# A change to a kernel

A Trainium2 kernel in raw Bass. Each change is traced through the code before it is run; then its result is given, and at the end why.

## The inputs

From the reference program:

~~~python
kernel_name = 'mk_gnn_preln_d4_gnn_r32_c1ab6c'
~~~

The reference program's inputs, by name, type and shape:

~~~text
x: float32 [3125, 128]
src: int32 [103125]
dst: int32 [103125]
edge_type_8: int32 [103125]
L0_gnn_W_root: float32 [128, 128]
L0_gnn_W_rel: float32 [128, 128]
L0_gnn_b_rel: float32 [128]
L0_gnn_gamma: float32 [128]
L0_gnn_beta: float32 [128]
L1_gnn_W_self0: float32 [128, 128]
L1_gnn_W_neigh0: float32 [128, 128]
L1_gnn_b0: float32 [128]
L1_gnn_W_self1: float32 [128, 128]
L1_gnn_W_neigh1: float32 [128, 128]
L1_gnn_b1: float32 [128]
L2_gnn_W_src: float32 [128, 128]
L2_gnn_b_src: float32 [128]
L2_gnn_W_dst: float32 [128, 128]
L2_gnn_b_dst: float32 [128]
L2_gnn_att: float32 [8, 16]
L2_gnn_bias_out: float32 [128]
L2_gnn_ln_gamma: float32 [128]
L2_gnn_ln_beta: float32 [128]
L3_gnn_w1: float32 [8, 128, 128]
L3_gnn_sl1: float32 [128, 128]
L3_gnn_b1: float32 [128]
L3_gnn_w2: float32 [8, 128, 128]
L3_gnn_sl2: float32 [128, 128]
L3_gnn_b2: float32 [128]
~~~

## The kernel

This version passes the check below. Parts that the changes do not touch are left out, as marked.

~~~python
from contextlib import ExitStack
import concourse.bass as bass
from concourse import mybir
F32 = mybir.dt.float32
I32 = mybir.dt.int32
ALU = mybir.AluOpType
ACT = mybir.ActivationFunctionType
AX = mybir.AxisListType
ENG = mybir.EngineType
P = 128
N = 3125
E = 103125
NT = -(-N // P)
NP = NT * P
LAST = N - (NT - 1) * P
ET = -(-E // P)
U = 13
IT = ET // U
BATCHES = ((0, 3), (3, 7), (7, 10), (10, U))
SPAN = ((0, 7), (7, U))
W = 4096 + P
R = 8
HEADS = 8
HD = P // HEADS
NCH = 8
CH = NP // NCH
EPS = 1e-5
BIG = 1e30
LEAD = 4
assert ET % U == 0 and ET * P >= E and CH * 4 <= 2048
class Lane:
    def __init__(self, eng, sem):
        self.eng, self.sem, self.n = eng, sem, 0
    def after(self, *marks):
        if self.n:
            self.eng.wait_ge(self.sem, self.n)
        for sem, n in marks:
            self.eng.wait_ge(sem, n)
        return self.eng
    def need(self, *marks):
        for sem, n in marks:
            self.eng.wait_ge(sem, n)
        return self.eng
    def did(self, ins):
        ins.then_inc(self.sem, 1)
        self.n += 1
        return (self.sem, self.n)
    def now(self):
        return (self.sem, self.n)
class Dma:
    def __init__(self, sem):
        self.sem, self.n = sem, 0
    def did(self, ins):
        ins.then_inc(self.sem, 16)
        self.n += 16
        return (self.sem, self.n)
    def now(self):
        return (self.sem, self.n)
def build(nc, a, out):
    with ExitStack() as ctx:
        def sem(name):
            return ctx.enter_context(nc.semaphore(name))
        def sb(name, shape, dt=F32):
            return ctx.enter_context(nc.sbuf_tensor(name, shape, dt))
        V = Lane(nc.vector, sem("s_dve"))
        A = Lane(nc.scalar, sem("s_act"))
        T = Lane(nc.tensor, sem("s_pe"))
        G = Lane(nc.gpsimd, sem("s_pool"))
        hot_n, mm_n, add_n = sem("s_onehot"), sem("s_product"), sem("s_added")
        tr_n, trc_n, rl_n, lk_n = sem("s_hotT"), sem("s_hotT_copied"), sem("s_relu"), sem("s_leaky")
        lg_n, lgc_n = sem("s_logits"), sem("s_logits_copied")
        s_row = [sem(f"s_row{k}") for k in range(U)]
        s_win = [sem(f"s_win{k}") for k in range(U)]
        s_save = [sem(f"s_save{g}") for g in range(len(BATCHES))]
        s_lgout = sem("s_logits_out")
        s_lp = [sem("s_probA"), sem("s_probB")]
        s_xe = [sem("s_rowsA"), sem("s_rowsB")]
        msg_n, pb_n = sem("s_msg"), sem("s_pbc")
        cnt = {}
        START = 16
        for s in (s_lgout, *s_save, *s_row, *s_win, *s_lp, *s_xe):
            cnt[s] = 0
        for s in (hot_n, mm_n, add_n, tr_n, trc_n, rl_n, lk_n, lg_n, lgc_n, msg_n, pb_n):
            nc.vector.sem_inc(s, START)
            cnt[s] = START
        X = sb("X", [P, NT, P])
        H = sb("H", [P, NT, P])
        HT = sb("HT", [P, NP])
        B1 = sb("B1", [P, NT, P])
        B1T = B1[:, :, :].rearrange("p t d -> p (t d)")
        invdeg = sb("invdeg", [P, NP])
        acc = sb("acc", [P, 2, W])
        buffers = sb("edge_buffers", [P, 4, U, P])
        rows = buffers[:, 0]
        hot = buffers[:, 1]
        win = buffers[:, 2]
        pbc = buffers[:, 3]
        hotT = pbc
        srcs = sb("srcs", [P, ET + U], I32)
        relidx = sb("relidx", [P, ET + U], I32)
        rel = sb("rel", [P, ET + U])
        d0 = sb("d0", [P, ET + U + 1], I32)
        d0row = sb("d0row", [1, IT + 1, 16], I32)
        iota_i = sb("iota_i", [P, P], I32)
        iota = sb("iota", [P, P])
        ident = sb("ident", [P, P])
        ones = sb("ones", [P, P])
        Wt = {n: sb("w_" + n, [P, P]) for n in ("L0_rel", "L0_root", "L1_s0", "L1_n0", "L1_s1", "L1_n1",
                                                "L3_sl1", "L3_sl2")}
        wrel = sb("wrel", [P, R, P])
        bcol = {n: sb("c_" + n, [P, 1]) for n in ("L0_b_rel", "L0_gamma", "L0_beta", "L2_att")}
        bfull = {n: sb("f_" + n, [P, P]) for n in ("L1_b0", "L1_b1", "L3_b1", "L3_b2", "L2_bias_out",
                                                   "L2_ln_gamma", "L2_ln_beta")}
        w_sd = sb("w_sd", [P, 2 * P])
        b_sd = sb("b_sd", [P, 2 * P])
        attm = sb("attm", [P, HEADS])
        st = {n: sb("st_" + n, [P, NT]) for n in ("sum", "mean", "var", "sd", "rstd")}
        st["sd8"] = sb("st_rden", [P, NT, HEADS])
        bn = {n: sb("bn_" + n, [P, 1]) for n in ("sum", "mean", "ss", "var", "sd", "rstd", "scale")}
        rl = sb("rl", [P, 3, P])
        lk = sb("lk", [P, 3, P])
        lgs = sb("lgs", [P, U * HEADS])
        prob = sb("prob", [P, U, HEADS])
        lg = sb("lg", [P, ET, HEADS])
        fst = sb("fst", [P, ET])
        lst = sb("lst", [P, ET])
        dstr = {n: sb("dstr_" + n, [P, ET], I32) for n in ("own", "prev", "next")}
        car = sb("car", [P, 2 * HEADS])
        cs = sb("cs", [HEADS, 4, P])
        pb = [ctx.enter_context(nc.psum_tensor(f"bank{i}", [P, 512], F32)) for i in range(8)]
        stage = [b[:, 0:R, :] for b in (rows, hot, win, pbc)]
        def dram(name, shape):
            return nc.dram_tensor(name, shape, F32, kind="Internal").ap()
        tabs = [dram(f"tab{i}", [NP, P]) for i in range(3)]
        xs_t, xd_t = dram("xs_t", [NP, P]), dram("xd_t", [W, P])
        rel_t = dram("rel_t", [R * NP, P])
        xs_e = dram("xs_e", [IT, P, U, P])
        lg_e = dram("lg_e", [ET * P, HEADS])
        pr_e = dram("pr_e", [ET * P, HEADS])
        s_in = Dma(sem("s_in"))
        s_x = Dma(sem("s_x"))
        s_par = Dma(sem("s_par"))
        mz = V.did(V.after().memset(X[:, NT - 1, :], 0.0))
        mz2 = V.did(V.after().memset(srcs[:, ET:ET + U], 0))
        V.did(V.after().memset(rel[:, ET:ET + U], 0.0))
        V.did(V.after().memset(relidx[:, ET:ET + U], 0))
        d0z = V.did(V.after().memset(d0[:, ET:ET + U + 1], 0))
        onz = V.did(V.after().memset(ones[:, :], 1.0))
        nc.sync.wait_ge(*mz)
        s_x.did(nc.sync.dma_start(X[:, 0:NT - 1, :], a["x"][0:(NT - 1) * P, :].rearrange("(t p) d -> p t d", p=P)))
        s_x.did(nc.sync.dma_start(X[0:LAST, NT - 1, :], a["x"][(NT - 1) * P:N, :]))
        typ = B1T[:, 0:ET].bitcast(I32)
        dcol = B1T[:, ET:2 * ET].bitcast(I32)
        nc.sync.wait_ge(*d0z)
        s_in.did(nc.sync.dma_start(srcs[:, 0:ET], a["src_col"]))
        s_in.did(nc.sync.dma_start(typ, a["type_col"]))
        s_in.did(nc.sync.dma_start(dcol, a["dst_col"]))
# ... lines 158 to 161 left out
               "L1_s1": a["L1_gnn_W_self1"], "L1_n1": a["L1_gnn_W_neigh1"]}
        wraw = {n: win[:, j, :] for j, n in enumerate(raw)}
        for n, src in raw.items():
            s_par.did(nc.sync.dma_start(wraw[n], src))
        for dst, k in ((Wt["L0_rel"], "L0_gnn_W_rel"), (Wt["L0_root"], "L0_gnn_W_root"),
                       (w_sd[:, 0:P], "L2_gnn_W_src"), (w_sd[:, P:2 * P], "L2_gnn_W_dst"),
                       (Wt["L3_sl1"], "L3_gnn_sl1"), (Wt["L3_sl2"], "L3_gnn_sl2")):
            s_par.did(nc.sync.dma_start(dst[:, :], a[k]))
        s_par.did(nc.sync.dma_start(wrel[:, :, :], a["L3_gnn_w1"].rearrange("r d e -> d r e")))
        for n, k in (("L0_b_rel", "L0_gnn_b_rel"), ("L0_gamma", "L0_gnn_gamma"), ("L0_beta", "L0_gnn_beta")):
            s_par.did(nc.sync.dma_start(bcol[n][:, :], a[k].rearrange("(d a) -> d a", a=1)))
        s_par.did(nc.sync.dma_start(bcol["L2_att"][:, :], a["L2_gnn_att"].rearrange("h (c a) -> (h c) a", a=1)))
        for dst, k in ((bfull["L1_b0"], "L1_gnn_b0"), (bfull["L1_b1"], "L1_gnn_b1"),
                       (bfull["L3_b1"], "L3_gnn_b1"), (bfull["L3_b2"], "L3_gnn_b2"),
                       (b_sd[:, 0:P], "L2_gnn_b_src"), (b_sd[:, P:2 * P], "L2_gnn_b_dst"),
                       (bfull["L2_bias_out"], "L2_gnn_bias_out"), (bfull["L2_ln_gamma"], "L2_gnn_ln_gamma"),
                       (bfull["L2_ln_beta"], "L2_gnn_ln_beta")):
            s_par.did(nc.sync.dma_start(dst[:, :], a[k].rearrange("(a d) -> a d", a=1).to_broadcast([P, P])))
        G.did(G.after().memset(ident[:, :], 0.0))
        idn = G.did(G.after().affine_select(out=ident[:, :], in_=ident[:, :], compare_op=ALU.not_equal, fill=1.0,
                                            base=0, pattern=[[-1, P]], channel_multiplier=1))
        io = G.did(G.after().iota(iota_i[:, :], pattern=[[1, P]], base=0, channel_multiplier=0))
        G.did(G.after().memset(attm[:, :], 1.0))
        G.did(G.after().affine_select(out=attm[:, :], in_=attm[:, :], compare_op=ALU.is_ge, fill=0.0,
                                      base=0, pattern=[[-HD, HEADS]], channel_multiplier=1))
        am = G.did(G.after().affine_select(out=attm[:, :], in_=attm[:, :], compare_op=ALU.is_ge, fill=0.0,
                                           base=HD - 1, pattern=[[HD, HEADS]], channel_multiplier=-1))
        V.did(V.after(io).tensor_copy(iota[:, :], iota_i[:, :]))
        V.did(V.after(s_in.now()).scalar_tensor_tensor(out=relidx[:, 0:ET], in0=typ, scalar=float(NP),
                                                       in1=srcs[:, 0:ET], op0=ALU.mult, op1=ALU.add))
        tabled = V.did(V.after().tensor_tensor(rel[:, 0:ET], dcol, d0[:, 0:ET], ALU.subtract))
        V.did(V.after().tensor_copy(d0row[0:1, :, 0:U], d0[0:1, 0:ET + U].rearrange("p (i k) -> p i k", k=U)))
        tabled = V.now()
        V.did(V.after(am, s_par.now()).tensor_scalar(attm[:, :], attm[:, :], bcol["L2_att"][:, 0:1], None, ALU.mult))
        V.did(V.after().tensor_tensor(fst[:, :], dstr["own"][:, :], dstr["prev"][:, :], ALU.not_equal))
        V.did(V.after().tensor_tensor(lst[:, :], dstr["own"][:, :], dstr["next"][:, :], ALU.not_equal))
        T.need(idn, s_par.now())
        for j, n in enumerate(raw):
            tw = T.did(nc.tensor.transpose(pb[4][:, j * P:(j + 1) * P], wraw[n], ident[:, :]))
        A.need(tw)
        for j, n in enumerate(raw):
            A.did(nc.scalar.activation(Wt[n][:, :], pb[4][:, j * P:(j + 1) * P], ACT.Copy))
        wt_ready = A.now()
        last_evac = {b: wt_ready for b in (4, 5, 6, 7)}
        rot = [0]
        def groups(per_bank=4):
            for g in range(0, NT, per_bank):
                b = 4 + rot[0] % 4
                rot[0] += 1
                yield b, list(range(g, min(g + per_bank, NT)))
        def turn(src_tiles, evac, *marks):
            T.need(*marks)
            for b, tiles in groups():
                T.need(last_evac[b])
                for j, t in enumerate(tiles):
                    m = T.did(nc.tensor.transpose(pb[b][:, j * P:(j + 1) * P], src_tiles(t), ident[:, :]))
                last_evac[b] = evac(pb[b][:, 0:len(tiles) * P], tiles, m)
        def product(terms, evac, *marks, per_bank=4):
            T.need(*marks)
            for b, tiles in groups(per_bank):
                T.need(last_evac[b])
                w = 512 // per_bank
                for j, t in enumerate(tiles):
                    for n, (lhs, rhs) in enumerate(terms):
                        m = nc.tensor.matmul(pb[b][:, j * w:(j + 1) * w], lhs[:, t * P:(t + 1) * P], rhs,
                                             start=(n == 0), stop=(n == len(terms) - 1))
                    m = T.did(m)
                last_evac[b] = evac(pb[b][:, 0:len(tiles) * w], tiles, m)
        def tiles_of(arr, tiles):
            return arr[:, tiles[0]:tiles[-1] + 1, :].rearrange("p t d -> p (t d)")
        def cols_of(arr, tiles):
            return arr[:, tiles[0] * P:(tiles[-1] + 1) * P]
        def to(dst, view, func=ACT.Copy):
            def evac(ps, tiles, m):
                A.need(m)
                return A.did(nc.scalar.activation(view(dst, tiles), ps, func))
            return evac
        def add_to_x(ps, tiles, m):
            V.after(m)
            xv = tiles_of(X, tiles)
            return V.did(nc.vector.tensor_tensor(xv, xv, ps, ALU.add))
        def plus_row(dst, row, then=None):
            def evac(ps, tiles, m):
                V.after(m)
                w = row.shape[1]
                rb = row[:, :].unsqueeze(1).to_broadcast([P, len(tiles), w])
                m = V.did(nc.vector.tensor_tensor(dst[:, tiles[0]:tiles[-1] + 1, :],
                                                  ps.rearrange("p (t d) -> p t d", d=w), rb, ALU.add))
                return then(tiles, m) if then else m
            return evac
        def plus_own(ps, tiles, m):
            V.after(m)
            m = V.did(nc.vector.tensor_tensor(tiles_of(H, tiles), ps, tiles_of(B1, tiles), ALU.add))
            A.did(A.after(m).activation(tiles_of(H, tiles), tiles_of(H, tiles), ACT.Relu))
            return m
        def bc(col):
            return col.unsqueeze(2).to_broadcast([P, NT, P])
        def normalise(src, dst):
            V.did(V.after().tensor_reduce(st["sum"][:, :], src[:, :, :], AX.X, ALU.add))
            V.did(V.after().tensor_scalar(st["mean"][:, :], st["sum"][:, :], 1.0 / P, None, ALU.mult))
            m = V.did(V.after().tensor_tensor(dst[:, :, :], src[:, :, :], bc(st["mean"][:, :]), ALU.subtract))
            m = A.did(A.after(m).activation(B1[:, :, :], dst[:, :, :], ACT.Square))
            V.did(V.after(m).tensor_reduce(st["var"][:, :], B1[:, :, :], AX.X, ALU.add))
            m = V.did(V.after().tensor_scalar(st["var"][:, :], st["var"][:, :], 1.0 / P, EPS, ALU.mult, ALU.add))
            m = A.did(A.after(m).activation(st["sd"][:, :], st["var"][:, :], ACT.Sqrt))
            return V.did(V.after(m).reciprocal(st["rstd"][:, :], st["sd"][:, :]))
        def pre_norm():
            normalise(X, H)
            return V.did(V.after().scalar_tensor_tensor(out=H[:, :, :], in0=H[:, :, :], scalar=0.0,
                                                        in1=bc(st["rstd"][:, :]), op0=ALU.max, op1=ALU.mult))
        s_tab = Dma(sem("s_tab"))
        def write_table(tab, src, mark):
            nc.sync.wait_ge(*mark)
            return s_tab.did(nc.sync.dma_start(tab.rearrange("(t p) d -> p t d", p=P), src[:, :, :]))
        def batch_of(k):
            return next(b for b, (lo, hi) in enumerate(BATCHES) if lo <= k < hi)
        def one_hot(k, col):
            return nc.vector.tensor_scalar(hot[:, k, :], iota[:, :], rel[:, bass.ds(col, 1)], None, ALU.is_equal)
        def first_hots():
            for k in range(LEAD):
                one_hot(k, k).then_inc(hot_n, 1)
        def clear_acc(n):
            ins = V.after().memset(acc[:, 0:n, 0:NP + P], 0.0)
            ins.then_inc(add_n, 1)
            cnt[add_n] += 1
        def first_nodes(eng, tile):
            row = d0row[0:1, tile // U, 0:U]
            return nc.values_load_multi_w_load_instructions(row, engines=(eng,), min_val=0, max_val=N)[1]
        def add_window(k, i, first, base, mmbase, n):
            nc.vector.wait_ge(mm_n, mmbase + i * U + (k + 1))
            nc.vector.wait_ge(add_n, base + i * U + k)
            av = acc[:, 0:n, bass.ds(first, P)]
            pv = pb[k % 4][:, 0:n * P].rearrange("p (a w) -> p a w", a=n)
            nc.vector.tensor_tensor(av, av, pv, ALU.add).then_inc(add_n, 1)
        def bank_free(k, i, base):
            nc.tensor.wait_ge(add_n, base + i * U + (k - 3 if k else 0))
        def gather_rows(table, index):
            for t in range(ET):
                k = t % U
                if t >= U:
                    nc.gpsimd.wait_ge(mm_n, cnt[mm_n] + t - U + 1)
                nc.gpsimd.indirect_dma_start(
                    rows[:, k, :], None, table[:, :],
                    bass.IndirectOffsetOnAxis(ap=index[:, t:t + 1], axis=0)).then_inc(s_row[k], 16)
        def edge_sum(table, index, ready, with_degree=False, beside=None):
            n = 2 if with_degree else 1
            clear_acc(n)
            nc.gpsimd.wait_ge(*tabled)
            nc.gpsimd.wait_ge(*ready)
            nc.gpsimd.wait_ge(mm_n, cnt[mm_n])
            gather_rows(table, index)
            V.after()
            first_hots()
            if beside:
                beside()
            base = {s: cnt[s] for s in (hot_n, mm_n, add_n, *s_row)}
            for i in range(IT):
                first = first_nodes(ENG.DVE, i * U)
                for k in range(U):
                    nc.tensor.wait_ge(hot_n, base[hot_n] + i * U + (k + 1))
                    bank_free(k, i, base[add_n])
                    nc.tensor.wait_ge(s_row[k], base[s_row[k]] + i * 16 + 16)
                    m = nc.tensor.matmul(pb[k % 4][:, 0:P], rows[:, k, :], hot[:, k, :], start=True, stop=True)
                    if with_degree:
                        m = nc.tensor.matmul(pb[k % 4][:, P:2 * P], ones[:, :], hot[:, k, :], start=True, stop=True)
                    m.then_inc(mm_n, 1)
                    one_hot((k + LEAD) % U, i * U + (k + LEAD)).then_inc(hot_n, 1)
                    add_window(k, i, first[k], base[add_n], base[mm_n], n)
            cnt[hot_n] += ET + LEAD
            cnt[mm_n] += ET
            cnt[add_n] += ET
            for s in s_row:
                cnt[s] += 16 * IT
            V.need((add_n, cnt[add_n]), (hot_n, cnt[hot_n]))
            return (add_n, cnt[add_n])
        AT = acc[:, 0, 0:NP]
        DG = acc[:, 1, 0:NP]
        V.need(s_x.now())
        h = pre_norm()
        tab = write_table(tabs[0], H, h)
        turn(lambda t: H[:, t, :], to(HT, cols_of), h)
        summed = edge_sum(tabs[0], srcs, tab, with_degree=True)
        for c in range(NCH):
            b = 4 + c % 4
            T.need(last_evac[b], A.now(), summed)
# ... lines 347 to 354 left out
        V.did(V.after().tensor_scalar(bn["mean"][:, :], bn["sum"][:, :], 1.0 / N, None, ALU.mult))
        m = V.did(V.after().tensor_scalar(B1T[:, :], B1T[:, :], bn["mean"][:, 0:1], None, ALU.subtract))
# ... lines 357 to 360 left out
        V.did(V.after(m).reciprocal(bn["rstd"][:, :], bn["sd"][:, :]))
        m = V.did(V.after().tensor_tensor(bn["scale"][:, :], bn["rstd"][:, :], bcol["L0_gamma"][:, :], ALU.mult))
        m = A.did(A.after(m).activation(HT[:, :], B1T[:, :], ACT.Relu, bias=bcol["L0_beta"][:, 0:1],
                                        scale=bn["scale"][:, 0:1]))
        turn(lambda t: HT[:, t * P:(t + 1) * P], add_to_x, m)
        h = pre_norm()
        A.need(T.now())
        tab = write_table(tabs[1], H, h)
        turn(lambda t: H[:, t, :], to(HT, cols_of), h)
        def own1():
            product([(HT, Wt["L1_s0"][:, :])], plus_row(B1, bfull["L1_b0"]), A.now())
            V.did(V.after().tensor_scalar(invdeg[:, :], DG, 1.0, None, ALU.max))
            V.did(V.after().reciprocal(invdeg[:, :], invdeg[:, :]))
        edge_sum(tabs[1], srcs, tab, beside=own1)
        m = V.did(V.after().tensor_tensor(AT, AT, invdeg[:, :], ALU.mult))
        V.need(tab)
        product([(AT, Wt["L1_n0"][:, :])], plus_own, m)
        tab = write_table(tabs[2], H, A.now())
        A.need(T.now())
        turn(lambda t: H[:, t, :], to(HT, cols_of), A.now())
        V.need(T.now())
        def own2():
            product([(HT, Wt["L1_s1"][:, :])], add_to_x, A.now())
            V.did(V.after().tensor_tensor(X[:, :, :], X[:, :, :],
                                          bfull["L1_b1"][:, :].unsqueeze(1).to_broadcast([P, NT, P]), ALU.add))
        edge_sum(tabs[2], srcs, tab, beside=own2)
        m = V.did(V.after().tensor_tensor(AT, AT, invdeg[:, :], ALU.mult))
        product([(AT, Wt["L1_n1"][:, :])], add_to_x, m)
        V.need(tab)
        h = pre_norm()
        A.need(T.now())
        turn(lambda t: H[:, t, :], to(HT, cols_of), h)
        both = acc[:, :, :].rearrange("p a w -> p (a w)")[:, 0:NT * 2 * P].rearrange("p (t d) -> p t d", d=2 * P)
        V.need(T.now())
        product([(HT, w_sd[:, :])], plus_row(both, b_sd), A.now(), per_bank=2)
        nc.sync.wait_ge(*V.now())
        s_tab.did(nc.sync.dma_start(xs_t.rearrange("(t p) d -> p t d", p=P), both[:, :, 0:P]))
        t2 = s_tab.did(nc.sync.dma_start(xd_t[0:NP, :].rearrange("(t p) d -> p t d", p=P), both[:, :, P:2 * P]))
        for q, s in enumerate((*s_save, s_lgout)):
            lo, hi = q * P // (len(s_save) + 1), (q + 1) * P // (len(s_save) + 1)
            nc.sync.dma_start(xd_t[NP + lo:NP + hi, :], ones[lo:hi, :]).then_inc(s, 16)
            cnt[s] += 16
            nc.sync.wait_ge(s, cnt[s])
        tab = s_tab.now()
        TS = [k % 2 for k in range(U - 1)] + [2]
        TB = [(0, 1, 5)[s] for s in TS]
        EB = [(2, 3, 6)[s] for s in TS]
        def load_window(k, tile):
            first = nc.sync.value_load(d0[0:1, bass.ds(tile, 1)], min_val=0, max_val=N)
            return nc.sync.dma_start(win[:, k, :], xd_t[bass.ds(first, P), :])
        nc.gpsimd.wait_ge(*tab)
        nc.sync.wait_ge(*tab)
        nc.sync.wait_ge(mm_n, cnt[mm_n])
        nc.gpsimd.wait_ge(mm_n, cnt[mm_n])
        nc.tensor.wait_ge(*A.now())
        with nc.allow_non_contiguous_dma(reason="window rows"):
            for k in range(U):
                load_window(k, k).then_inc(s_win[k], 16)
                cnt[s_win[k]] += 16
        V.after()
        first_hots()
        V.did(V.after(T.now()).tensor_tensor(H[:, :, :], H[:, :, :],
                                             bfull["L2_bias_out"][:, :].unsqueeze(1).to_broadcast([P, NT, P]), ALU.add))
        base = dict(cnt)
        A.after()
        def turn_hot(k):
            nc.tensor.transpose(pb[TB[k]][:, 0:P], hot[:, k, :], ident[:, :]).then_inc(tr_n, 1)
        def copy_hot(k):
            nc.scalar.activation(hotT[:, k, :], pb[TB[k]][:, 0:P], ACT.Copy).then_inc(trc_n, 1)
        for k in (0, 1):
            nc.tensor.wait_ge(hot_n, base[hot_n] + k + 1)
            turn_hot(k)
        nc.scalar.wait_ge(tr_n, base[tr_n] + 1)
        copy_hot(0)
        for t in range(ET):
            k = t % U
            b = batch_of(k)
            if t >= U and k == BATCHES[b][0]:
                nc.gpsimd.wait_ge(s_save[b], cnt[s_save[b]] + (t // U) * 16)
            nc.gpsimd.indirect_dma_start(
                rows[:, k, :], None, xs_t[:, :],
                bass.IndirectOffsetOnAxis(ap=srcs[:, t:t + 1], axis=0)).then_inc(s_row[k], 16)
        for i in range(IT):
            n0 = i * U
            first = first_nodes(ENG.SP, n0 + U)
            for lo, hi in BATCHES:
                nc.sync.wait_ge(mm_n, base[mm_n] + n0 + hi)
                for k in range(lo, hi):
                    nc.sync.dma_start(win[:, k, :], xd_t[bass.ds(first[k], P), :]).then_inc(s_win[k], 16)
            nc.sync.wait_ge(lgc_n, base[lgc_n] + i + 1)
            nc.sync.dma_start(lg_e.rearrange("(t p) h -> p t h", p=P)[:, bass.ds(n0, U), :],
                              lgs[:, :].rearrange("p (k h) -> p k h", k=U)).then_inc(s_lgout, 16)
            def logits(j):
                nc.tensor.wait_ge(lk_n, base[lk_n] + n0 + (j + 1))
                nc.tensor.matmul(pb[4][:, j * HEADS:(j + 1) * HEADS], lk[:, TS[j], :], attm[:, :],
                                 start=True, stop=True).then_inc(lg_n, 1)
            for k in range(U):
                nc.tensor.wait_ge(hot_n, base[hot_n] + n0 + (k + 3))
                nc.tensor.wait_ge(trc_n, base[trc_n] + n0 + (k + 1))
                turn_hot((k + 2) % U)
                nc.scalar.wait_ge(tr_n, base[tr_n] + n0 + (k + 2))
                copy_hot((k + 1) % U)
                nc.tensor.wait_ge(s_win[k], base[s_win[k]] + i * 16)
                nc.tensor.wait_ge(lk_n, base[lk_n] + n0 + (k - 1))
                nc.tensor.matmul(pb[EB[k]][:, 0:P], win[:, k, :], hotT[:, k, :], start=True, stop=False)
                nc.tensor.wait_ge(s_row[k], base[s_row[k]] + i * 16 + 16)
                nc.tensor.matmul(pb[EB[k]][:, 0:P], rows[:, k, :], ident[:, :], start=False,
                                 stop=True).then_inc(mm_n, 1)
                nc.scalar.wait_ge(mm_n, base[mm_n] + n0 + (k + 1))
                nc.scalar.wait_ge(lk_n, base[lk_n] + n0 + (k - 1))
                nc.scalar.activation(rl[:, TS[k], :], pb[EB[k]][:, 0:P], ACT.Relu, scale=0.8).then_inc(rl_n, 1)
                g = batch_of(k)
                lo, hi = BATCHES[g]
                if k == hi - 1:
                    nc.scalar.dma_start(xs_e[bass.ds(i, 1), :, lo:hi, :].rearrange("i p k d -> (i p) (k d)"),
                                        rows[:, lo:hi, :].rearrange("p k d -> p (k d)")).then_inc(s_save[g], 16)
                nc.vector.wait_ge(tr_n, base[tr_n] + n0 + (k + 1))
                one_hot((k + LEAD) % U, n0 + (k + LEAD)).then_inc(hot_n, 1)
                nc.vector.wait_ge(rl_n, base[rl_n] + n0 + (k + 1))
                nc.vector.wait_ge(lg_n, base[lg_n] + n0 + (k - 1 if k > 1 else 0))
                nc.vector.scalar_tensor_tensor(out=lk[:, TS[k], :], in0=pb[EB[k]][:, 0:P], scalar=0.2,
                                               in1=rl[:, TS[k], :], op0=ALU.mult, op1=ALU.add).then_inc(lk_n, 1)
                if k == 2:
                    nc.tensor.wait_ge(lgc_n, base[lgc_n] + i)
                if k > 1:
                    logits(k - 2)
            logits(U - 2)
            logits(U - 1)
            nc.scalar.wait_ge(lg_n, base[lg_n] + n0 + U)
            nc.scalar.wait_ge(s_lgout, base[s_lgout] + i * 16)
            nc.scalar.activation(lgs[:, :], pb[4][:, 0:U * HEADS], ACT.Copy).then_inc(lgc_n, 1)
        for s in (mm_n, trc_n, rl_n, lk_n, lg_n):
            cnt[s] += ET
# ... lines 494 to 511 left out
        def scan(v, f, heads, backward):
            turned = slice(None, None, -1) if backward else slice(None)
            fs = f[:, turned]
            for vs in [v[:, turned, h] for h in range(HEADS)] if heads else [v[:, turned]]:
                V.did(V.after().tensor_tensor_scan(vs, fs, vs, -BIG, ALU.add, ALU.max))
            V.did(V.after().tensor_tensor_scan(fs, fs, fs, 0.0, ALU.min, ALU.min))
# ... lines 518 to 563 left out
        def load_edges(g, it):
            lo, hi = SPAN[g]
            nc.sync.dma_start(rows[:, lo:hi, :].rearrange("p k d -> p (k d)"),
                              xs_e[bass.ds(it, 1), :, lo:hi, :].rearrange("i p k d -> (i p) (k d)")
                              ).then_inc(s_xe[g], 16)
            nc.sync.dma_start(prob[:, lo:hi, :],
                              pr_e.rearrange("(t p) h -> p t h", p=P)[:, bass.ds(it * U + lo, hi - lo), :]
                              ).then_inc(s_lp[g], 16)
# ... lines 572 to 578 left out
        def attend(i, load_next):
# ... lines 580 to 594 left out
            for k in range(U):
                if k in (0, 3):
# ... lines 597 to 600 left out
                    nc.scalar.wait_ge(s_lp[ga], base[s_lp[ga]] + i * 16)
                    nc.scalar.wait_ge(mm_n, base[mm_n] + i * U + (hi - U))
                    nc.scalar.activation(pbc[:, lo:hi, :].rearrange("p k (h c) -> p (k h) c", c=HD), pg,
                                         ACT.Copy).then_inc(pb_n, 1)
                nc.tensor.wait_ge(hot_n, base[hot_n] + i * U + (k + 1))
                bank_free(k, i, base[add_n])
                if k in (0, SPAN[1][0]):
                    g = int(k > 0)
                    nc.tensor.wait_ge(msg_n, base[msg_n] + i * 2 + (g + 1))
                    nc.tensor.wait_ge(pb_n, base[pb_n] + i * 2 + (g + 1))
                nc.tensor.matmul(pb[k % 4][:, 0:P], win[:, k, :], hot[:, k, :], start=True, stop=True)
                nc.tensor.matmul(pb[k % 4][:, P:2 * P], pbc[:, k, :], hot[:, k, :], start=True,
                                 stop=True).then_inc(mm_n, 1)
                one_hot((k + LEAD) % U, i * U + (k + LEAD)).then_inc(hot_n, 1)
                add_window(k, i, first[k], base[add_n], base[mm_n], 2)
        for i in range(IT):
# ... lines 617 to 627 left out
        done = (add_n, cnt[add_n])
        def to_rden(ps, tiles, m):
            V.after(m)
            d = ps.rearrange("p (t h c) -> p t h c", h=HEADS, c=HD)[:, :, :, 0]
            r8 = rden[:, tiles[0]:tiles[-1] + 1, :]
            V.did(nc.vector.tensor_scalar(r8, d, 1e-30, None, ALU.max))
            return V.did(V.after().reciprocal(r8, r8))
        def weigh(ps, tiles, m):
            V.after(m)
            k = len(tiles) * HEADS
            b1, hv = tiles_of(B1, tiles), tiles_of(H, tiles)
            rb = rden[:, tiles[0]:tiles[-1] + 1, :].rearrange("p t h -> p (t h)").unsqueeze(2).to_broadcast([P, k, HD])
            m = V.did(nc.vector.tensor_tensor(b1.rearrange("p (k c) -> p k c", c=HD),
                                              ps.rearrange("p (k c) -> p k c", c=HD), rb, ALU.mult))
            V.did(V.after().tensor_tensor(hv, hv, b1, ALU.add))
            return m
        turn(lambda t: DG[:, t * P:(t + 1) * P], to_rden, done)
        turn(lambda t: AT[:, t * P:(t + 1) * P], weigh, done)
        def bcr(n):
            return bfull[n][:, :].unsqueeze(1).to_broadcast([P, NT, P])
# ... lines 648 to 656 left out
        s_rt = [Dma(sem(f"s_rtab{j}")) for j in range(len(stage))]
        wload = s_par.now()
        def relation_tables(*marks):
            T.need(*marks)
            for t in range(NT):
                sl = t % len(stage)
                for half in (0, 1):
                    b = 4 + 2 * (t % 2) + half
                    T.need(last_evac[b])
                    m = T.did(nc.tensor.matmul(pb[b][:, :], HT[:, t * P:(t + 1) * P],
                                               wrel[:, 4 * half:4 * half + 4, :].rearrange("d r e -> d (r e)"),
                                               start=True, stop=True))
                    dst = stage[sl][:, 4 * half:4 * half + 4, :].rearrange("p r e -> p (r e)")
                    if half == 0:
                        A.need(m, s_rt[sl].now())
                        last_evac[b] = ma = A.did(nc.scalar.activation(dst, pb[b][:, :], ACT.Copy))
                    else:
                        V.need(m, s_rt[sl].now())
                        last_evac[b] = mv = V.did(nc.vector.tensor_copy(dst, pb[b][:, :]))
                nc.sync.wait_ge(*ma)
                nc.sync.wait_ge(*mv)
                s_rt[sl].did(nc.sync.dma_start(
                    rel_t.rearrange("(r t p) e -> t p r e", r=R, p=P)[t], stage[sl]))
            for s in s_rt[1:]:
                nc.gpsimd.wait_ge(*s.now())
            V.need(s_rt[1].now())
            return s_rt[0].now()
        V.need((hot_n, cnt[hot_n]))
        ready = relation_tables(A.now(), s_par.now())
        wused = T.now()
        nc.sync.wait_ge(*wused)
        w2 = s_par.did(nc.sync.dma_start(wrel[:, :, :], a["L3_gnn_w2"].rearrange("r d e -> d r e")))
        def own_into_b1(w, bias):
            return lambda: product([(HT, Wt[w][:, :])], plus_row(B1, bfull[bias]), A.now())
        m = edge_sum(rel_t, relidx, ready, beside=own_into_b1("L3_sl1", "L3_b1"))
        turn(lambda t: AT[:, t * P:(t + 1) * P], plus_own, m)
        A.need(T.now())
        turn(lambda t: H[:, t, :], to(HT, cols_of), A.now())
        A.need((mm_n, cnt[mm_n]))
        V.need((mm_n, cnt[mm_n]), T.now())
        ready = relation_tables(A.now(), w2)
        m = edge_sum(rel_t, relidx, ready, beside=own_into_b1("L3_sl2", "L3_b2"))
        def relu_to_x(ps, tiles, m):
            V.after(m)
            b1, xv = tiles_of(B1, tiles), tiles_of(X, tiles)
            m = V.did(nc.vector.tensor_tensor(b1, ps, b1, ALU.add))
            V.did(V.after().scalar_tensor_tensor(out=xv, in0=b1, scalar=0.0, in1=xv, op0=ALU.max, op1=ALU.add))
            return m
        turn(lambda t: AT[:, t * P:(t + 1) * P], relu_to_x, m)
        nc.sync.wait_ge(*V.now())
        s_out = Dma(sem("s_out"))
        s_out.did(nc.sync.dma_start(out[0:(NT - 1) * P, :].rearrange("(t p) d -> p t d", p=P), X[:, 0:NT - 1, :]))
        s_out.did(nc.sync.dma_start(out[(NT - 1) * P:N, :], X[0:LAST, NT - 1, :]))
        nc.sync.wait_ge(*s_out.now())
def kernel(**inputs):
    import numpy as np
    import concourse.bacc as bacc
    from concourse.bass_utils import run_bass_kernel_spmd
    pad = ET * P - E
    src, dst, typ = (np.ascontiguousarray(inputs[n]) for n in ("src", "dst", "edge_type_8"))
    src = np.concatenate([src, np.zeros(pad, src.dtype)])
    typ = np.concatenate([typ, np.zeros(pad, typ.dtype)])
    dst = np.concatenate([dst, np.full(pad, N, dst.dtype)])
# ... lines 720 to 731 left out
    aps = {n: nc.dram_tensor("in_" + n, v.shape, mybir.dt.from_np(v.dtype), kind="ExternalInput").ap()
           for n, v in arrays.items()}
    out = nc.dram_tensor("out", (N, P), F32, kind="ExternalOutput").ap()
# ... lines 735 to 738 left out
~~~

## The check

Each version is built for the chip and then run in the instruction-level simulator with its race detector on. The run must end, and the outputs must be finite and agree with the reference within bounds. A version can fail by a data race, a semaphore race, a deadlock, NaN or inf, wrong values, a read of memory that it has not written, or a refusal by the build. The simulator fills memory that was never written with NaN and refuses most reads of bytes that still belong to an earlier tile.

## Change 1, to the kernel above

~~~diff
--- before.py
+++ after.py
@@ -27,6 +27,9 @@
 EPS = 1e-5
 BIG = 1e30
 LEAD = 4
+STRIDE = 512 - P
+BANKS = 8
+LASTFIRST = NP - P
 assert ET % U == 0 and ET * P >= E and CH * 4 <= 2048
 class Lane:
     def __init__(self, eng, sem):
@@ -70,17 +73,19 @@
         tr_n, trc_n, rl_n, lk_n = sem("s_hotT"), sem("s_hotT_copied"), sem("s_relu"), sem("s_leaky")
         lg_n, lgc_n = sem("s_logits"), sem("s_logits_copied")
         s_row = [sem(f"s_row{k}") for k in range(U)]
+        s_odd = [sem(f"s_oddrow{k}") for k in range(U)]
         s_win = [sem(f"s_win{k}") for k in range(U)]
         s_save = [sem(f"s_save{g}") for g in range(len(BATCHES))]
         s_lgout = sem("s_logits_out")
         s_lp = [sem("s_probA"), sem("s_probB")]
         s_xe = [sem("s_rowsA"), sem("s_rowsB")]
         msg_n, pb_n = sem("s_msg"), sem("s_pbc")
+        hots_n, summed_n = sem("s_round_hots"), sem("s_tile_summed")
         cnt = {}
         START = 16
-        for s in (s_lgout, *s_save, *s_row, *s_win, *s_lp, *s_xe):
+        for s in (s_lgout, *s_save, *s_row, *s_odd, *s_win, *s_lp, *s_xe):
             cnt[s] = 0
-        for s in (hot_n, mm_n, add_n, tr_n, trc_n, rl_n, lk_n, lg_n, lgc_n, msg_n, pb_n):
+        for s in (hot_n, mm_n, add_n, tr_n, trc_n, rl_n, lk_n, lg_n, lgc_n, msg_n, pb_n, hots_n, summed_n):
             nc.vector.sem_inc(s, START)
             cnt[s] = START
         X = sb("X", [P, NT, P])
@@ -101,15 +106,18 @@
         rel = sb("rel", [P, ET + U])
         d0 = sb("d0", [P, ET + U + 1], I32)
         d0row = sb("d0row", [1, IT + 1, 16], I32)
+        offrow = sb("offrow", [1, IT + 1, 16], I32)
         iota_i = sb("iota_i", [P, P], I32)
         iota = sb("iota", [P, P])
         ident = sb("ident", [P, P])
         ones = sb("ones", [P, P])
+        zeros = sb("zeros", [P, 512], mybir.dt.bfloat16)
         Wt = {n: sb("w_" + n, [P, P]) for n in ("L0_rel", "L0_root", "L1_s0", "L1_n0", "L1_s1", "L1_n1",
                                                 "L3_sl1", "L3_sl2")}
         wrel = sb("wrel", [P, R, P])
-        bcol = {n: sb("c_" + n, [P, 1]) for n in ("L0_b_rel", "L0_gamma", "L0_beta", "L2_att")}
-        bfull = {n: sb("f_" + n, [P, P]) for n in ("L1_b0", "L1_b1", "L3_b1", "L3_b2", "L2_bias_out",
+        bcol = {n: sb("c_" + n, [P, 1]) for n in ("L0_b_rel", "L0_gamma", "L0_beta", "L2_att",
+                                                    "L3_b1", "L3_b2")}
+        bfull = {n: sb("f_" + n, [P, P]) for n in ("L1_b0", "L1_b1", "L2_bias_out",
                                                    "L2_ln_gamma", "L2_ln_beta")}
         w_sd = sb("w_sd", [P, 2 * P])
         b_sd = sb("b_sd", [P, 2 * P])
@@ -127,7 +135,9 @@
         dstr = {n: sb("dstr_" + n, [P, ET], I32) for n in ("own", "prev", "next")}
         car = sb("car", [P, 2 * HEADS])
         cs = sb("cs", [HEADS, 4, P])
-        pb = [ctx.enter_context(nc.psum_tensor(f"bank{i}", [P, 512], F32)) for i in range(8)]
+        sums = ctx.enter_context(nc.psum_tensor("sums", [P, BANKS * 512], F32))
+        pb = [sums[:, i * 512:(i + 1) * 512] for i in range(BANKS)]
+        bank = sums[:, :].rearrange("p (j c) -> p j c", c=512)
         stage = [b[:, 0:R, :] for b in (rows, hot, win, pbc)]
         def dram(name, shape):
             return nc.dram_tensor(name, shape, F32, kind="Internal").ap()
@@ -145,6 +155,7 @@
         V.did(V.after().memset(rel[:, ET:ET + U], 0.0))
         V.did(V.after().memset(relidx[:, ET:ET + U], 0))
         d0z = V.did(V.after().memset(d0[:, ET:ET + U + 1], 0))
+        V.did(V.after().memset(zeros[:, :], 0.0))
         onz = V.did(V.after().memset(ones[:, :], 1.0))
         nc.sync.wait_ge(*mz)
         s_x.did(nc.sync.dma_start(X[:, 0:NT - 1, :], a["x"][0:(NT - 1) * P, :].rearrange("(t p) d -> p t d", p=P)))
@@ -168,11 +179,11 @@
                        (Wt["L3_sl1"], "L3_gnn_sl1"), (Wt["L3_sl2"], "L3_gnn_sl2")):
             s_par.did(nc.sync.dma_start(dst[:, :], a[k]))
         s_par.did(nc.sync.dma_start(wrel[:, :, :], a["L3_gnn_w1"].rearrange("r d e -> d r e")))
-        for n, k in (("L0_b_rel", "L0_gnn_b_rel"), ("L0_gamma", "L0_gnn_gamma"), ("L0_beta", "L0_gnn_beta")):
+        for n, k in (("L0_b_rel", "L0_gnn_b_rel"), ("L0_gamma", "L0_gnn_gamma"), ("L0_beta", "L0_gnn_beta"),
+                     ("L3_b1", "L3_gnn_b1"), ("L3_b2", "L3_gnn_b2")):
             s_par.did(nc.sync.dma_start(bcol[n][:, :], a[k].rearrange("(d a) -> d a", a=1)))
         s_par.did(nc.sync.dma_start(bcol["L2_att"][:, :], a["L2_gnn_att"].rearrange("h (c a) -> (h c) a", a=1)))
         for dst, k in ((bfull["L1_b0"], "L1_gnn_b0"), (bfull["L1_b1"], "L1_gnn_b1"),
-                       (bfull["L3_b1"], "L3_gnn_b1"), (bfull["L3_b2"], "L3_gnn_b2"),
                        (b_sd[:, 0:P], "L2_gnn_b_src"), (b_sd[:, P:2 * P], "L2_gnn_b_dst"),
                        (bfull["L2_bias_out"], "L2_gnn_bias_out"), (bfull["L2_ln_gamma"], "L2_gnn_ln_gamma"),
                        (bfull["L2_ln_beta"], "L2_gnn_ln_beta")):
@@ -189,9 +200,18 @@
         V.did(V.after(io).tensor_copy(iota[:, :], iota_i[:, :]))
         V.did(V.after(s_in.now()).scalar_tensor_tensor(out=relidx[:, 0:ET], in0=typ, scalar=float(NP),
                                                        in1=srcs[:, 0:ET], op0=ALU.mult, op1=ALU.add))
+        V.did(V.after().tensor_scalar(d0[:, 0:ET], d0[:, 0:ET], float(LASTFIRST), None, ALU.min))
         tabled = V.did(V.after().tensor_tensor(rel[:, 0:ET], dcol, d0[:, 0:ET], ALU.subtract))
         V.did(V.after().tensor_copy(d0row[0:1, :, 0:U], d0[0:1, 0:ET + U].rearrange("p (i k) -> p i k", k=U)))
         tabled = V.now()
+        off = B1T[0:1, 2 * ET:3 * ET + U]
+        V.did(V.after().tensor_scalar(off, d0[0:1, 0:ET + U], float(STRIDE), None, ALU.is_ge))
+        for j in range(2, BANKS):
+            V.did(V.after().scalar_tensor_tensor(out=off, in0=d0[0:1, 0:ET + U], scalar=float(j * STRIDE),
+                                                 in1=off, op0=ALU.is_ge, op1=ALU.add))
+        V.did(V.after().scalar_tensor_tensor(out=off, in0=off, scalar=float(P),
+                                             in1=d0[0:1, 0:ET + U], op0=ALU.mult, op1=ALU.add))
+        placed = V.did(V.after().tensor_copy(offrow[0:1, :, 0:U], off.rearrange("p (i k) -> p i k", k=U)))
         V.did(V.after(am, s_par.now()).tensor_scalar(attm[:, :], attm[:, :], bcol["L2_att"][:, 0:1], None, ALU.mult))
         V.did(V.after().tensor_tensor(fst[:, :], dstr["own"][:, :], dstr["prev"][:, :], ALU.not_equal))
         V.did(V.after().tensor_tensor(lst[:, :], dstr["own"][:, :], dstr["next"][:, :], ALU.not_equal))
@@ -334,6 +354,92 @@
                 cnt[s] += 16 * IT
             V.need((add_n, cnt[add_n]), (hot_n, cnt[hot_n]))
             return (add_n, cnt[add_n])
+        def slot(t):
+            return (rows if t % (2 * U) < U else win)[:, t % U, :]
+        def slot_sem(t):
+            return (s_row if t % (2 * U) < U else s_odd)[t % U]
+        def round_hots(i):
+            return (hot, pbc)[i % 2]
+        def zeros_into_banks(start, stop):
+            for j in range(BANKS):
+                m = nc.tensor.matmul(pb[j], zeros[:, 0:P], zeros[:, :], start=start, stop=stop)
+            return T.did(m)
+        def clear_banks():
+            T.need(A.now(), V.now())
+            return zeros_into_banks(start=True, stop=False)
+        def sum_in_banks(table, index, ready):
+            hots0, summed0 = cnt[hots_n], cnt[summed_n]
+            got0 = {s: cnt[s] for s in (*s_row, *s_odd)}
+            def gather_rows_of_tiles():
+                nc.gpsimd.wait_ge(*tabled)
+                nc.gpsimd.wait_ge(*ready)
+                nc.gpsimd.wait_ge(mm_n, cnt[mm_n])
+                for t in range(ET):
+                    nc.gpsimd.wait_ge(summed_n, summed0 + max(0, t - 2 * U + 1))
+                    nc.gpsimd.indirect_dma_start(
+                        slot(t), None, table[:, :],
+                        bass.IndirectOffsetOnAxis(ap=index[:, t:t + 1], axis=0)).then_inc(slot_sem(t), 16)
+            def compare_rounds():
+                nc.vector.wait_ge(mm_n, cnt[mm_n])
+                nc.vector.wait_ge(summed_n, summed0)
+                for i in range(IT):
+                    if i > 1:
+                        nc.vector.wait_ge(summed_n, summed0 + (i - 1) * U)
+                    nc.vector.tensor_tensor(round_hots(i)[:, :, :], iota[:, :].unsqueeze(1).to_broadcast([P, U, P]),
+                                            rel[:, i * U:(i + 1) * U].unsqueeze(2).to_broadcast([P, U, P]),
+                                            ALU.is_equal).then_inc(hots_n, 1)
+            def places(i):
+                return nc.values_load_multi_w_load_instructions(
+                    offrow[0:1, i, 0:U], engines=(ENG.PE,), min_val=0, max_val=BANKS * 512 - P,
+                    skip_runtime_bounds_check_because="clamped on the chip")[1]
+            def add_tiles():
+                nc.tensor.wait_ge(*placed)
+                place = places(0)
+                for i in range(IT):
+                    nc.tensor.wait_ge(hots_n, hots0 + i + 1)
+                    for k in range(U):
+                        t = i * U + k
+                        nc.tensor.wait_ge(slot_sem(t), got0[slot_sem(t)] + 16 * (t // (2 * U) + 1))
+                        nc.tensor.matmul(sums[:, bass.ds(place[k], P)], slot(t), round_hots(i)[:, k, :],
+                                         start=False, stop=False).then_inc(summed_n, 1)
+                    if i < IT - 1:
+                        place = places(i + 1)
+            gather_rows_of_tiles()
+            compare_rounds()
+            add_tiles()
+            closed = zeros_into_banks(start=False, stop=True)
+            cnt[hots_n] += IT
+            cnt[summed_n] += ET
+            for s in (*s_row, *s_odd):
+                cnt[s] += 16 * (IT // 2)
+            return closed
+        def mean_of_banks(done, j):
+            lo = j * STRIDE
+            w = STRIDE if j < BANKS - 1 else 512
+            av = AT[:, lo:lo + w]
+            m = A.did(A.after(done).activation(av, pb[j][:, 0:w], ACT.Copy))
+            V.after(m)
+            if j:
+                head = AT[:, lo:lo + P]
+                V.did(nc.vector.tensor_tensor(head, head, pb[j - 1][:, STRIDE:512], ALU.add))
+                V.after()
+            return V.did(nc.vector.tensor_tensor(av, av, invdeg[:, lo:lo + w], ALU.mult))
+        def own_into_banks(w):
+            clear_banks()
+            for j in range(BANKS):
+                lo = j * STRIDE
+                n = STRIDE if j < BANKS - 1 else 512
+                nc.tensor.matmul(pb[j][:, 0:n], Wt[w][:, :], HT[:, lo:lo + n], start=False, stop=False)
+        def relu_of_banks(dst, bias, done):
+            b = bcol[bias][:, 0:1]
+            head = dst[:, STRIDE:BANKS * STRIDE].rearrange("p (j c) -> p j c", c=STRIDE)[:, :, 0:P]
+            t = A.did(A.after(done).activation(head, bank[:, 0:BANKS - 1, STRIDE:512], ACT.Identity, bias=b))
+            m = V.did(V.after(t).tensor_tensor(head, head, bank[:, 1:BANKS, 0:P], ALU.add))
+            A.did(nc.scalar.activation(dst[:, 0:P], pb[0][:, 0:P], ACT.Relu, bias=b))
+            mid = dst[:, 0:(BANKS - 1) * STRIDE].rearrange("p (j c) -> p j c", c=STRIDE)[:, :, P:STRIDE]
+            A.did(nc.scalar.activation(mid, bank[:, 0:BANKS - 1, P:STRIDE], ACT.Relu, bias=b))
+            A.did(nc.scalar.activation(dst[:, (BANKS - 1) * STRIDE + P:NP], pb[BANKS - 1][:, P:512], ACT.Relu, bias=b))
+            return A.did(A.after(m).activation(head, head, ACT.Relu))
         AT = acc[:, 0, 0:NP]
         DG = acc[:, 1, 0:NP]
         V.need(s_x.now())
@@ -367,25 +473,32 @@
         A.need(T.now())
         tab = write_table(tabs[1], H, h)
         turn(lambda t: H[:, t, :], to(HT, cols_of), h)
-        def own1():
-            product([(HT, Wt["L1_s0"][:, :])], plus_row(B1, bfull["L1_b0"]), A.now())
-            V.did(V.after().tensor_scalar(invdeg[:, :], DG, 1.0, None, ALU.max))
-            V.did(V.after().reciprocal(invdeg[:, :], invdeg[:, :]))
-        edge_sum(tabs[1], srcs, tab, beside=own1)
-        m = V.did(V.after().tensor_tensor(AT, AT, invdeg[:, :], ALU.mult))
+        clear_banks()
+        V.did(V.after().tensor_scalar(invdeg[:, :], DG, 1.0, None, ALU.max))
+        V.did(V.after().reciprocal(invdeg[:, :], invdeg[:, :]))
+        done = sum_in_banks(tabs[1], srcs, tab)
         V.need(tab)
-        product([(AT, Wt["L1_n0"][:, :])], plus_own, m)
+        for j in range(BANKS):
+            mean = mean_of_banks(done, j)
+        for b in (4, 5, 6, 7):
+            last_evac[b] = mean
+        def relu_rows(tiles, m):
+            A.did(A.after(m).activation(tiles_of(H, tiles), tiles_of(H, tiles), ACT.Relu))
+            return m
+        product([(AT, Wt["L1_n0"][:, :]), (HT, Wt["L1_s0"][:, :])], plus_row(H, bfull["L1_b0"], relu_rows), mean)
         tab = write_table(tabs[2], H, A.now())
         A.need(T.now())
         turn(lambda t: H[:, t, :], to(HT, cols_of), A.now())
         V.need(T.now())
-        def own2():
-            product([(HT, Wt["L1_s1"][:, :])], add_to_x, A.now())
-            V.did(V.after().tensor_tensor(X[:, :, :], X[:, :, :],
-                                          bfull["L1_b1"][:, :].unsqueeze(1).to_broadcast([P, NT, P]), ALU.add))
-        edge_sum(tabs[2], srcs, tab, beside=own2)
-        m = V.did(V.after().tensor_tensor(AT, AT, invdeg[:, :], ALU.mult))
-        product([(AT, Wt["L1_n1"][:, :])], add_to_x, m)
+        clear_banks()
+        V.did(V.after().tensor_tensor(X[:, :, :], X[:, :, :],
+                                      bfull["L1_b1"][:, :].unsqueeze(1).to_broadcast([P, NT, P]), ALU.add))
+        done = sum_in_banks(tabs[2], srcs, tab)
+        for j in range(BANKS):
+            mean = mean_of_banks(done, j)
+        for b in (4, 5, 6, 7):
+            last_evac[b] = mean
+        product([(AT, Wt["L1_n1"][:, :]), (HT, Wt["L1_s1"][:, :])], add_to_x, mean)
         V.need(tab)
         h = pre_norm()
         A.need(T.now())
@@ -410,8 +523,8 @@
             return nc.sync.dma_start(win[:, k, :], xd_t[bass.ds(first, P), :])
         nc.gpsimd.wait_ge(*tab)
         nc.sync.wait_ge(*tab)
-        nc.sync.wait_ge(mm_n, cnt[mm_n])
-        nc.gpsimd.wait_ge(mm_n, cnt[mm_n])
+        nc.sync.wait_ge(summed_n, cnt[summed_n])
+        nc.gpsimd.wait_ge(summed_n, cnt[summed_n])
         nc.tensor.wait_ge(*A.now())
         with nc.allow_non_contiguous_dma(reason="window rows"):
             for k in range(U):
@@ -679,30 +792,29 @@
                     rel_t.rearrange("(r t p) e -> t p r e", r=R, p=P)[t], stage[sl]))
             for s in s_rt[1:]:
                 nc.gpsimd.wait_ge(*s.now())
-            V.need(s_rt[1].now())
+            V.need(s_rt[1].now(), s_rt[3].now())
             return s_rt[0].now()
         V.need((hot_n, cnt[hot_n]))
         ready = relation_tables(A.now(), s_par.now())
         wused = T.now()
         nc.sync.wait_ge(*wused)
         w2 = s_par.did(nc.sync.dma_start(wrel[:, :, :], a["L3_gnn_w2"].rearrange("r d e -> d r e")))
-        def own_into_b1(w, bias):
-            return lambda: product([(HT, Wt[w][:, :])], plus_row(B1, bfull[bias]), A.now())
-        m = edge_sum(rel_t, relidx, ready, beside=own_into_b1("L3_sl1", "L3_b1"))
-        turn(lambda t: AT[:, t * P:(t + 1) * P], plus_own, m)
-        A.need(T.now())
-        turn(lambda t: H[:, t, :], to(HT, cols_of), A.now())
-        A.need((mm_n, cnt[mm_n]))
-        V.need((mm_n, cnt[mm_n]), T.now())
-        ready = relation_tables(A.now(), w2)
-        m = edge_sum(rel_t, relidx, ready, beside=own_into_b1("L3_sl2", "L3_b2"))
-        def relu_to_x(ps, tiles, m):
-            V.after(m)
-            b1, xv = tiles_of(B1, tiles), tiles_of(X, tiles)
-            m = V.did(nc.vector.tensor_tensor(b1, ps, b1, ALU.add))
-            V.did(V.after().scalar_tensor_tensor(out=xv, in0=b1, scalar=0.0, in1=xv, op0=ALU.max, op1=ALU.add))
-            return m
-        turn(lambda t: AT[:, t * P:(t + 1) * P], relu_to_x, m)
+        own_into_banks("L3_sl1")
+        done = sum_in_banks(rel_t, relidx, ready)
+        m = relu_of_banks(HT, "L3_b1", done)
+        for b in (4, 5, 6, 7):
+            last_evac[b] = m
+        T.need(V.now())
+        V.need((summed_n, cnt[summed_n]))
+        A.need((summed_n, cnt[summed_n]))
+        ready = relation_tables(m, w2)
+        own_into_banks("L3_sl2")
+        done = sum_in_banks(rel_t, relidx, ready)
+        m = relu_of_banks(B1T, "L3_b2", done)
+        for b in (4, 5, 6, 7):
+            last_evac[b] = m
+        T.need(V.now())
+        turn(lambda t: B1T[:, t * P:(t + 1) * P], add_to_x, m)
         nc.sync.wait_ge(*V.now())
         s_out = Dma(sem("s_out"))
         s_out.did(nc.sync.dma_start(out[0:(NT - 1) * P, :].rearrange("(t p) d -> p t d", p=P), X[:, 0:NT - 1, :]))
~~~

### Trace

1. The diff in order.
   - Constants: STRIDE = 384, BANKS = 8, LASTFIRST = 3072.
   - Semaphores: `s_odd[13]` from 0, `hots_n` and `summed_n` from 16.
   - SBUF: adds `offrow`, bf16 `zeros`, `bcol` L3_b1 and L3_b2; drops two `bfull` tiles.
   - PSUM: one `sums` [128, 4096], with `pb` and `bank` as views.
   - Setup: clamps `d0`, computes `off` in B1T, fills `offrow`.
   - New helpers: `slot`, `clear_banks`, `sum_in_banks`, `mean_of_banks`, `own_into_banks`, `relu_of_banks`.
   - L1: two edge sums move to banks and the own products merge into `product`.
   - L2: entry waits move from `mm_n` to `summed_n`.
   - L3: `V.need` gains `s_rt[3]`; both sums use banks, `relu_of_banks`, and a last `turn` of B1T.

2. Does it still fit? Bytes per partition before:
   - X, H, HT, B1, invdeg 64000; acc 33792; buffers 26624.
   - srcs, relidx, rel 9828; d0 3280; d0row 4032.
   - iota pair, ident, ones 2048; Wt 4096; wrel 4096; bfull 3584; w_sd and b_sd 2048.
   - st 1300; rl and lk 3072; lgs and prob 832; lg 25792; fst and lst 6448; dstr 9672; car and cs 2112; small columns 76.
   
   The sum is 206732. The change adds 4032 + 1024 + 8 - 1024 = 4040, giving 210772. The Trainium skill's SBUF page leaves about 208 KiB, so about 2,000 remain for padding. PSUM is 16 KiB, exactly full.

3. Do the windows land right? NT = 25, NP = 3200, ET = 806, IT = 62. `off` is d0 + 128·j, with j the number of multiples 384..2688 reached.
   - d0 = 0 gives 0. d0 = 383 gives 383, ending at 511.
   - d0 = 384 gives 512. d0 = 3072 gives j = 7 and 3968, ending at 4096.
   
   No window crosses a bank. Clamping only lowers d0 above 3072; dst is at most 3125, so `rel` there is at most 53. `xd_t` windows read the same clamped d0. `off` occupies B1T columns 1612..2430, clear of typ and dcol (0..1611). PE waits `placed` before its first load.

4. Can the gathers overwrite a live slot?
   - Tile 25 waits summed0 + 0. Tile 26 reuses rows[0] and waits summed0 + 1, so tile 0's matmul is complete. Tile 39 reuses win[0] and waits +14, so tile 13 is complete.
   - Row semaphores: tile 0 waits got0 + 16, tile 26 waits +32, tile 805 waits 16·31. Each kind gets 31 increments of 16, matching `16 * (IT // 2)`. One slot's next DMA follows consumption of its last, so no two in flight share a semaphore.

5. Are the one-hots guarded? Round 0 fills hot, round 1 pbc, round 2 waits summed0 + 13, and round 61 waits summed0 + 780, when round 59 is finished. PE round i waits hots0 + i + 1. Entry waits on `mm_n` cover the layer 0 and attend readers. After relation_tables, `V.need(s_rt[1].now(), s_rt[3].now())` covers the DMA reads of hot and pbc; gpsimd waits the others and `ready`.

6. Is accumulation sound? `clear_banks` waits A and V, then writes zeros with start=True across eight whole banks, setting every bit. Later matmuls use start=False and add. The last zeros matmul closes each bank, and `done` is its T mark. In own_into_banks the widths 384·7 + 512 cover all 3200 columns. The fp32 and bf16 operands are never mixed within one matmul.

7. Does `mean_of_banks` collide? A copies pb[j] while V, having waited for copy j, adds pb[j-1][:, 384:512]. A may run ahead to pb[j+1] and beyond, having finished j-1. The engines therefore touch different banks. The overlap holds nodes 384j..384j+127, the right head. V waits its own lane before multiplying.

8. Are the L1 products ordered? AT is rewritten only after `done`, behind PE's earlier reads. `mean` gates PE. H is overwritten after `V.need(tab)`, and relu_rows precedes the table through A.now(). Before HT is rewritten, `A.need(T.now())` stands. The bias on X now precedes the merged L1_n1 and L1_s1 sum, which changes only rounding. The L2 waits on `summed_n` cover the rows and win readers; V reached hot after `done` through A's mark.

9. `relu_of_banks`, issue order:
   - A: head from `bank[:, 0:BANKS - 1, STRIDE:512]`, mark t, banks 0..6.
   - V: `V.after(t)`, adds `bank[:, 1:BANKS, 0:P]`, mark m, banks 1..7.
   - A: dst[:, 0:P] from pb[0].
   - A: mid from `bank[:, 0:BANKS - 1, P:STRIDE]`, banks 0..6.
   - A: tail from pb[7][:, 128:512].
   - A: waits m, relu on head.
   
   SBUF destinations are disjoint: heads are columns 0..127 of each 384 block from 384, mid is 128..383, and the tail starts at 2816. Values are right: bias enters once per column and relu follows the full sum.

10. Does anything keep V's bank read apart from A's mid read? V waits only t. A's three middle instructions are plain `A.did(nc.scalar.activation(...))` with no wait on m; m appears only in the final `A.after(m)`. So V reading banks 1..7 is unordered with A reading banks 1..6 and then 7, on all four quadrants. The columns differ (0..127 against 128..383), yet the Trainium skill's PSUM page says ScalarE and VectorE reads of one bank and quadrant collide, disjoint columns included, and the guard must be by bank. V streams 7·128 = 896 elements per partition. A's pb[0] piece is only 128 elements before its 7·256 = 1792 element mid, so overlap is very likely. It happens for HT and again for B1T.

11. Remaining L3 places. HT is rewritten after `done`; the second relation_tables takes m, which follows both engines, and w2. A and V wait `summed_n` before staging. The final turn waits last_evac = m and V.now(), transposing B1T into add_to_x. No further fault. Attend and kernel are partly left out; their printed uses of cnt[mm_n] agree with the new waits.

12. Weighing: counts, slots, offsets and values close. The one open place is step 10, first met in the L3_b1 call: an unordered two-engine access to the same PSUM banks. It is read against read, so a detector that counts only conflicts with a write would let it through, and then finite correct values would follow. By the bank rule the forecast is a PSUM bank conflict.

Verdict before the run: it fails with a data race (chance of passing: 42 in 100).

### Result

The version failed with a data race.

~~~text
PsumBankConflict: PSUM bank conflict (core 0): DVE READ(sums) and the earlier Activation READ(sums) both use PSUM bank 1, partitions 0-31, and nothing orders them: the earlier instruction is Activation instruction #2160 and engine DVE is only synchronized with Activation instructions through #2158.
Prior Instruction I-102364 : ACT Activation out=[dt.float32@HT_set+128:[[3200, 128], [384, 7], [1, 256]]] in=[dt.float32@sums_set+128:[[4096, 128], [512, 7], [1, 256]], dt.float32@c_L3_b1_set:[[1, 128], [1, 1]], 1, 0] func=ActivationFunctionType.Relu  update:S[s_act]++1
Current Instruction I-102362 : DVE TensorTensor wait:S[s_act]>=111 out=[dt.float32@HT_set+384:[[3200, 128], [384, 7], [1, 128]]] in=[dt.float32@HT_set+384:[[3200, 128], [384, 7], [1, 128]], dt.float32@sums_set+512:[[4096, 128], [512, 7], [1, 128]]] op=AluOpType.add  update:S[s_dve]++1
~~~

## Trying a fix

Step 10 found this fault. The DVE add reads `sums_set+512`, banks 1 to 7, after `s_act>=111`, which is mark t and Activation #2158. The mid Relu, #2160, reads banks 0 to 6 unordered, hence bank 1, partitions 0-31.

~~~diff
--- before.py
+++ after.py
@@ -434,10 +434,10 @@
             b = bcol[bias][:, 0:1]
             head = dst[:, STRIDE:BANKS * STRIDE].rearrange("p (j c) -> p j c", c=STRIDE)[:, :, 0:P]
-            t = A.did(A.after(done).activation(head, bank[:, 0:BANKS - 1, STRIDE:512], ACT.Identity, bias=b))
-            m = V.did(V.after(t).tensor_tensor(head, head, bank[:, 1:BANKS, 0:P], ALU.add))
+            A.did(A.after(done).activation(head, bank[:, 0:BANKS - 1, STRIDE:512], ACT.Identity, bias=b))
             A.did(nc.scalar.activation(dst[:, 0:P], pb[0][:, 0:P], ACT.Relu, bias=b))
             mid = dst[:, 0:(BANKS - 1) * STRIDE].rearrange("p (j c) -> p j c", c=STRIDE)[:, :, P:STRIDE]
             A.did(nc.scalar.activation(mid, bank[:, 0:BANKS - 1, P:STRIDE], ACT.Relu, bias=b))
-            A.did(nc.scalar.activation(dst[:, (BANKS - 1) * STRIDE + P:NP], pb[BANKS - 1][:, P:512], ACT.Relu, bias=b))
+            t = A.did(nc.scalar.activation(dst[:, (BANKS - 1) * STRIDE + P:NP], pb[BANKS - 1][:, P:512], ACT.Relu, bias=b))
+            m = V.did(V.after(t).tensor_tensor(head, head, bank[:, 1:BANKS, 0:P], ALU.add))
             return A.did(A.after(m).activation(head, head, ACT.Relu))
         AT = acc[:, 0, 0:NP]
~~~

Mark t now follows all four Activation reads of the banks, so the DVE add starts after them, and the last Relu, which waits m, reads only SBUF. Both calls of `relu_of_banks` are mended. Counts and space stay the same, and the wait order has no cycle. The `mean_of_banks` reads stay on different banks. What remains is a fault after the first L3 sum that the stop hid; the printed staging and bank waits look closed. Chance of passing: 90 in 100.

The patched version passed the check.

The run confirms that with `t` taken from the tail activation the version passes the whole check; the patched version was not run on a chip. The patch cures the fault, in both calls of `relu_of_banks`. It gives up the overlap of the VectorE add with the mid and tail reads, and also with the pb[0] read, which shares no bank with the add. The printed lines show no other place to mend.

## Why change 1 failed

Two engines on one PSUM bank and quadrant must be ordered, reads included and disjoint columns included. The rule comes from the message and from the Trainium skill's PSUM page.

Before the change `plus_own` and `relu_to_x` let VectorE alone read these sums from PSUM, and the ScalarE Relu in `plus_own` worked on H in SBUF.

A run on a chip would go wrong when the two streams overlap: that page reports `PSUM_COLLISION`, status 1004 and mostly wrong data for colliding readers.

The trace in hindsight. The forecast of a failure was right, at 42 in 100 for passing. Step 10 decided it, by setting `V.after(t)` against three ScalarE reads that wait for nothing from VectorE. The doubt in step 12, that a detector "that counts only conflicts with a write would let it through", is settled: this one reports two reads. The patched version changes only this place and passes, which supports the closings of steps 2 to 8 and 11 under the simulator. Step 11 touched attend and kernel, which are partly left out.

To carry over. When the PSUM evacuation is split between ScalarE and VectorE, list the banks and quadrants each instruction reads and check that a wait, in one direction or the other, orders every ScalarE read of a shared bank and quadrant against the VectorE read, not only the one that produces VectorE's operand; disjoint columns and read against read give no protection.
